# A change to a kernel

A Trainium2 kernel in raw Bass. Each change is traced through the code before it is run; then its result is given, and at the end why.

## The inputs

The reference program's inputs, by name, type and shape:

~~~text
L0_attn_x: float32 [4, 1024, 256]
L0_attn_Wq: float32 [256, 256]
L0_attn_Wk: float32 [256, 256]
L0_attn_Wv: float32 [256, 256]
L0_attn_Wo: float32 [256, 256]
L0_attn_quadrant_weights: float32 [4]
L0_ffn_fast_b: float32 [16, 16]
L0_ffn_w_fc: float32 [1024, 256]
L0_ffn_w_proj: float32 [256, 1024]
L0_ffn_u: float32 [1024, 16]
L0_ffn_v: float32 [16, 256]
L0_ffn_gate: float32 []
L1_attn_A: float32 [256, 16, 16]
L1_attn_Bm: float32 [256, 16]
L1_attn_Cm: float32 [256, 16]
L1_attn_Dm: float32 [256]
L1_attn_ln_w: float32 [256]
L1_attn_ln_b: float32 [256]
L1_attn_W_out: float32 [256, 256]
L1_attn_b_out: float32 [256]
L1_ffn_Wg: float32 [256, 16]
L1_ffn_bg: float32 [16]
L1_ffn_bias: float32 [16]
L1_ffn_W1: float32 [16, 256, 512]
L1_ffn_b1: float32 [16, 512]
L1_ffn_W2: float32 [16, 512, 256]
L1_ffn_b2: float32 [16, 256]
~~~

## The kernel

This version passes the check below. Parts that the changes do not touch are left out, as marked.

~~~python
from contextlib import ExitStack
import concourse.bass as bass
from concourse import mybir
F32 = mybir.dt.float32
BF16 = mybir.dt.bfloat16
F32R = mybir.dt.float32r
I32 = mybir.dt.int32
U32 = mybir.dt.uint32
ALU = mybir.AluOpType
ACT = mybir.ActivationFunctionType
AX = mybir.AxisListType.X
ds = bass.ds
P = 128
BATCH, SEQ, D = 4, 1024, 256
T = BATCH * SEQ
NT = T // P
DK = D // P
CT = 4
CW = CT * P
NC = T // CW
BANK = 512
EPS = 1e-5
H, HD = 16, 16
HH = HD // 2
HG = 4
# ... lines 26 to 35 left out
RING = 3
E = 16
EH = 512
EK = EH // P
MT = (2 * T + E * (P - 1)) // P
class ChunkNorm:
    def __init__(self, nc, sem, sbuf, stack, name, src):
        self.nc, self.src = nc, src
# ... lines 44 to 76 left out
def chunks(eng, body, first=False):
# ... lines 78 to 90 left out
class Count:
    def __init__(self, sem):
        self.sem, self.n = sem, 0
    def mark(self, ins):
        ins.then_inc(self.sem, 1)
        self.n += 1
    def wait(self, eng):
        eng.wait_ge(self.sem, self.n)
def transformer_kernel(nc, ins, out, stop="end"):
# ... lines 100 to 105 left out
    out_tiles = out_rows.rearrange("(t p) d -> p t d", p=P)
# ... lines 107 to 109 left out
    def sem(name):
        phase_sems.append(nc.alloc_semaphore(name))
        return phase_sems[-1]
# ... lines 113 to 115 left out
            def _(pool):
                nc.clear_and_free_semaphores(phase_sems)
        phase_sems.clear()
    def sbuf(stack, name, shape, dt=F32):
        return stack.enter_context(nc.sbuf_tensor(name, shape, dt))
    with outer:
        ps = outer.enter_context(nc.psum_tensor("ps", [P, 8, BANK], F32))
        X = sbuf(outer, "X", [P, NT, D])
        ident = sbuf(outer, "ident", [P, P])
        identb = sbuf(outer, "identb", [P, P], BF16)
        pqk = nc.dram_tensor("qk_parts", [2, PARTS, DK, P, T], BF16, kind="Internal").ap()
        mid = ExitStack()
        with mid:
            ffw = FeedForwardWeights(sbuf, mid)
            with ExitStack() as st:
# ... lines 131 to 133 left out
                def load_qk(sp, u, r):
                    b, g = u // UPB, u % UPB
                    for side, pairs in ((1, PAIR_Q), (0, PAIR_K)):
                        for j, part in enumerate(pairs):
                            src = pqk.rearrange("s a k p t -> s a (k p) t").rearrange("s a (g h c) t -> s a g c h t", h=HG, c=HD)
                            sp.dma_start(KQ[r][j * HD:(j + 1) * HD, side],
                                         src[1 - side, part, ds(g, 1), :, :, ds(SEQ * b, SEQ)].rearrange("g c h t -> (g c) h t")).then_inc(kq_loaded[r], 16)
                with ExitStack() as s1:
# ... lines 142 to 162 left out
                    stored = [sem(f"parts_stored{h}") for h in range(2)]
                    with nc.Block() as block:
# ... lines 165 to 172 left out
                            def body(c, h):
                                if isinstance(c, int) and c == NC - 2:
                                    for h2 in range(2):
                                        sp.wait_ge(stored[h2], 16 * (NC // 2))
                                    for u in range(2):
                                        load_qk(sp, u, u)
                                sp.wait_ge(lo_ready, 2 * DK * (c + 2))
                                sp.sem_inc(parts_turn, 1)
                                sp.dma_start(pqk[:, :, :, :, ds(CW * c, CW)].rearrange("s a k p n -> p (s a k) n"),
                                             parts[:, h].rearrange("p s a k n -> p (s a k) n")).then_inc(stored[h], 16)
# ... lines 183 to 186 left out
                        def _(pool):
# ... lines 188 to 190 left out
                            for m in (ident, identb):
                                nc.gpsimd.affine_select(out=m[:], in_=m[:], compare_op=ALU.not_equal, fill=1.0, base=0,
                                                        pattern=[[-1, P]], channel_multiplier=1).then_inc(id_ready, 1)
# ... lines 194 to 201 left out
                            def body(c, h):
                                if more(c, 2):
                                    norm.root(pool, c + 2, h)
                                for m in range(2 * DK):
                                    pool.wait_ge(mid_ready, 2 * DK * c + m + 1)
                                    nc.gpsimd.tensor_tensor(part(h, m, 2), rest[:, m], part(h, m, 1), op=ALU.subtract).then_inc(lo_ready, 1)
                            chunks(pool, body)
                        @block.vector
                        def _(dve):
# ... lines 211 to 215 left out
                            steps = Count(quad_steps)
# ... lines 217 to 249 left out
                            def body(c, h):
                                if more(c, 1):
                                    norm.apply(dve, c + 1, 1 - h, lambda k: xn[:, 1 - h, k])
                                if more(c, 2):
                                    stats(c + 2, h)
                                for m in range(2 * DK):
                                    dve.wait_ge(hi_ready, 2 * DK * c + m + 1)
                                    dve.wait_ge(lo_ready, 2 * DK * c + m + 1)
                                    nc.vector.tensor_tensor(rest[:, m], ps[:, 2 + m], part(h, m, 0), op=ALU.subtract).then_inc(rest_ready, 1)
                                if more(c, 1):
                                    low(c + 1, 1 - h)
# ... lines 261 to 330 left out
                        def _(sp):
                            sp.dma_start(out_tiles, tiles).then_inc(done, 16)
                            sp.wait_ge(done, 16)
# ... lines 334 to 348 left out
class FeedForwardWeights:
# ... lines 350 to 364 left out
        self.f_loaded, self.p_loaded, self.small_loaded, self.mags, self.steps = (
            sem(n) for n in ("wf_loaded", "wp_loaded", "lowrank_loaded", "ffn_mags", "ffn_steps"))
# ... lines 367 to 370 left out
        for dst, src in ((self.u, u), (self.fb, fb), (self.v, v), (self.gate, gate.partition_broadcast(P)), (self.wo, wo)):
# ... lines 372 to 379 left out
    def quantise(self, nc, pool, above):
        sc, steps = self.sc, Count(self.steps)
        def step(ins):
            steps.mark(ins)
            steps.wait(pool)
# ... lines 385 to 414 left out
            def _(pool):
                with pool.Fori(0, NC // 2) as i:
                    for h in range(2):
                        c = 2 * i + h
                        pool.wait_ge(at_tr, c + 1)
                        nc.gpsimd.tensor_copy(flat(stage[:, h]), flat(ATT[:, ds(CT * c, CT), :])).then_inc(staged, 1)
# ... lines 421 to 428 left out
                def body(c, h):
                    act.wait_ge(at_tr, c + 3)
                    nc.scalar.copy(flat(aT[0][:, h]), two(0)).then_inc(ah_ready, 1)
# ... lines 432 to 455 left out
                def body(c, h):
                    if more(c, 1):
                        low(c + 1, 1 - h)
                    dve.wait_ge(o_done, c + 1)
                    chunk = flat(X[:, ds(CT * c, CT), :])
                    nc.vector.tensor_tensor(chunk, two(2 + 2 * h), chunk, op=ALU.add).then_inc(o_added, 1)
# ... lines 462 to 518 left out
def feed_forward(nc, sem, sbuf, ps, X, ident, ffw):
    wfT, wpT, pscale = ffw.wfT, ffw.wpT, ffw.pscale
    with ExitStack() as st:
        with ExitStack() as s1:
# ... lines 523 to 534 left out
            with nc.Block() as block:
                @block.gpsimd
                def _(pool):
# ... lines 538 to 541 left out
                    def add(c):
# ... lines 543 to 545 left out
                    def body(c, h):
                        if not (isinstance(c, int) and c < 2):
                            add(c - 2)
                        if more(c, 2):
                            norm.root(pool, c + 2, h)
# ... lines 551 to 603 left out
                    def body(c, h):
                        for m in range(FK):
                            act.wait_ge(h_done, FK * c + m + 1)
                            act.wait_ge(s_ready, FK * c + m + 1)
                            nc.scalar.activation(relu[:, m % 2], ps[:, 2 + m % HB], ACT.Relu).then_inc(relu_ready, 1)
                            if m > 0:
                                sq_high(c, h, m - 1)
                        sq_high(c, h, FK - 1)
                        if more(c, 1):
                            high(c + 1, 1 - h)
# ... lines 614 to 624 left out
                    def body(c, h):
                        pe.wait_ge(xl_ready, c + 1)
                        for m in range(FK):
                            pe.wait_ge(relu_ready, FK * c + m + 1)
                            todo = [p for dk in range(DK) for p in split_products([w[:, dk, m * P:(m + 1) * P] for w in wfT], [x[:, h, dk] for x in xT])]
                            for j, (w, x) in enumerate(todo):
                                last = nc.tensor.matmul(ps[:, 2 + m % HB], w, x, start=(j == 0), stop=(j == len(todo) - 1))
                            last.then_inc(h_done, 1)
                        if more(c, 1):
                            turn(c + 1, 1 - h)
                        if not is_first(c):
                            outputs(c - 1, 1 - h)
# ... lines 637 to 647 left out
N = 16
GC = P // N
NG = D // GC
SLOT = 4
# ... lines 652 to 656 left out
def ssm(nc, sem, sbuf, ps, X, ident, a_in, bm_in, cm_in, dm_in, lnw_in, lnb_in, wout_in, bout_in, by_k):
    zline = nc.dram_tensor("toeplitz_lines", [D, 2 * P], F32, kind="Internal").ap()
    NB = NG // SLOT
    HS = SLOT // 2
    W = GC * NT
    with ExitStack() as st:
# ... lines 663 to 666 left out
        with ExitStack() as s0:
# ... lines 668 to 698 left out
            x_steps, hmz, xs_ready, g_done, g_steps, T_done, T_kept, ks_done, hs_ready, hm_ready, y_done, y_kept = (
# ... lines 700 to 704 left out
            stored = [sem(f"z_stored{z}") for z in range(2)]
            loaded = [[sem(f"t_loaded{z}{j}") for j in range(SLOT)] for z in range(2)]
# ... lines 707 to 727 left out
            with nc.Block() as block:
# ... lines 729 to 762 left out
                def _(pool):
# ... lines 764 to 770 left out
                    nc.gpsimd.affine_select(out=mask[:], in_=mask[:], compare_op=ALU.is_ge, fill=0.0, base=0,
                                            pattern=[[-N, GC]], channel_multiplier=1).then_inc(mz, 1)
                    pool.wait_ge(mz, 2)
                    nc.gpsimd.affine_select(out=mask[:], in_=mask[:], compare_op=ALU.is_ge, fill=0.0, base=N - 1,
                                            pattern=[[N, GC]], channel_multiplier=-1).then_inc(mask_ready, 1)
                    pool.wait_ge(t_steps, 1)
                    nc.gpsimd.affine_select(out=turned[:], in_=turned[:], compare_op=ALU.not_equal, fill=1.0, base=1 - P,
                                            pattern=[[1, P]], channel_multiplier=1).then_inc(t_steps, 1)
# ... lines 779 to 781 left out
                    def body(made, used):
# ... lines 783 to 797 left out
                        tiles = ds(NT // NB * b, NT // NB)
# ... lines 799 to 801 left out
                def _(dve):
# ... lines 803 to 830 left out
                    def keep_level(b, z, l):
                        m = 1 << l
                        for h in range(2):
                            if l <= LEVELS:
                                dve.wait_ge(lv[h], LV * b + l + 2)
                                src, dst = pair(0, h), of_pair(W1, h)
# ... lines 837 to 849 left out
                    def beside_first(l):
                        if l < NC:
                            norm.stats(dve, l, l % 2)
                        if 0 < l <= NC:
                            tiles = slice(CT * (l - 1), CT * l)
# ... lines 855 to 884 left out
                    def body(made, used):
                        if made is not None:
                            build(made[0])
                        for l in range(LEVELS + 2):
                            if made is not None:
                                keep_level(*made, l)
                            if used is not None:
                                recur(used[0], l)
                            else:
                                beside_first(l)
                    batches(dve, body)
                @block.scalar
                def _(act):
# ... lines 898 to 904 left out
                    def keep_level(b, z, l):
                        m = 1 << l
                        for h in range(2):
                            act.wait_ge(lv[h], LV * b + l + 2)
                            src, dst = pair(1, h), of_pair(W2, h)
# ... lines 910 to 927 left out
                    def body(made, used):
                        if made is not None:
                            b = made[0]
                            for h in range(2):
                                act.wait_ge(lv[h], LV * b + 1)
                                nc.scalar.copy(of_pair(W2, h)[:, :, P:2 * P], pair(1, h)[:, :, 0:P]).then_inc(w2r[h], 1)
                        for l in range(LEVELS + 2):
                            if made is not None:
                                keep_level(*made, l)
                            if used is not None:
                                recur(used[0], l)
                    batches(act, body)
                @block.tensor
                def _(pe):
# ... lines 942 to 964 left out
                    def recur(b, z, l):
# ... lines 966 to 975 left out
                        elif 2 + NS <= l < 4 + NS:
                            p = l - 2 - NS
                            if p == 0:
                                pe.wait_ge(y_kept, 2 * b + 2)
                            for j in slots(p):
                                pe.wait_ge(loaded[z][j], 16 * (b // 2) + 16)
# ... lines 982 to 1038 left out
        ssm_output(nc, sem, sbuf, ps, X, Y, ident, woT, lnwb, turned)
def toeplitz(line):
    a = line.rearrange("a c n -> (a c) n")
    return bass.AP(tensor=a.tensor, offset=a.offset, ap=[[1, P], *a.ap])
def ssm_output(nc, sem, sbuf, ps, X, Y, ident, woT, lnwb, turned):
    with ExitStack() as st:
        yn = sbuf(st, "yn", [P, 2, CT, D])
        gT = sbuf(st, "gT", [P, 2, DK, CW])
        norm = ChunkNorm(nc, sem, sbuf, st, "lny", Y)
        n_tr, g_ready, o_done, o_added = (sem("so_" + n) for n in ("n_tr", "g_ready", "done", "added"))
        with nc.Block() as block:
            @block.gpsimd
            def _(pool):
                norm.start(pool)
                for c in range(2):
                    norm.root(pool, c, c)
                def body(c, h):
                    if more(c, 2):
                        norm.root(pool, c + 2, h)
                chunks(pool, body)
            @block.vector
            def _(dve):
                dve.sem_inc(o_added, 2)
# ... lines 1062 to 1064 left out
                def body(c, h):
                    if more(c, 2):
                        norm.stats(dve, c + 2, h)
                    if more(c, 1):
                        if not is_first(c):
                            dve.wait_ge(n_tr, c)
                        norm.apply(dve, c + 1, 1 - h, lambda k: yn[:, 1 - h, k])
                    if not is_first(c):
                        add(c - 1, 1 - h)
                def add(c, h):
                    dve.wait_ge(o_done, c + 1)
                    chunk = X[:, ds(CT * c, CT), :].rearrange("p k d -> p (k d)")
                    nc.vector.tensor_tensor(chunk, ps[:, 4 + 2 * h:6 + 2 * h].rearrange("p a n -> p (a n)"), chunk, op=ALU.add).then_inc(o_added, 1)
# ... lines 1078 to 1080 left out
            def _(act):
                def body(c, h):
                    act.wait_ge(n_tr, c + 1)
                    act.wait_ge(o_added, c + 1)
                    for dk in range(DK):
                        nc.scalar.activation(gT[:, h, dk], ps[:, 2 * h + dk], ACT.Gelu, bias=lnwb[:, 1, dk:dk + 1], scale=lnwb[:, 0, dk:dk + 1]).then_inc(g_ready, 1)
                chunks(act, body)
            @block.tensor
            def _(pe):
# ... lines 1090 to 1097 left out
                def body(c, h):
                    if more(c, 1):
                        turn(c + 1, 1 - h)
                    pe.wait_ge(g_ready, DK * (c + 1))
                    pe.wait_ge(o_added, c + 1)
                    for k in range(CT):
                        for dk in range(DK):
                            last = nc.tensor.matmul(ps[:, 4 + 2 * h + k // 2, (k % 2) * D:(k % 2 + 1) * D], gT[:, h, dk, k * P:(k + 1) * P], woT[:, dk],
                                                    start=(dk == 0 and k % 2 == 0), stop=(dk == DK - 1), skip_group_check=True)
# ... lines 1107 to 1122 stand in the diff
            xT = sbuf(s0, "e_xT", [P, 2, DK, CW])
            wg = sbuf(s0, "wg", [P, DK, E])
            bgb = sbuf(s0, "bgb", [P, 2, E])
            b1r = sbuf(s0, "b1r", [E * EK, P])
            L, hot1, hot2, tmp, C = (sbuf(s0, "r_" + n, [P, NT, E]) for n in ("logits", "hot1", "hot2", "tmp", "sums"))
# ... lines 1128 to 1137 stand in the diff
            in_lane = sbuf(s0, "r_in_lane", [P, 2, PLACES, P], BF16)
            in_tile = sbuf(s0, "r_in_tile", [P, 2, PLACES, 2, MT], BF16)
            is_tile = sbuf(s0, "r_is_tile", [P, 2, PLACES, MT], BF16)
            tab = sbuf(s0, "r_tab", [P, MT])
            held = xT[:].rearrange("p h k n -> p (h k n)")[:, 0:MT * E].rearrange("p (m e) -> p m e", e=E)
            ended = sbuf(s0, "r_ended", [P, MT])
            ne = sbuf(s0, "r_ne", [P, 4, E])
            ni = sbuf(s0, "r_ni", [P, 2, E], I32)
            ei, ti = sbuf(s0, "r_ei", [P, E], I32), sbuf(s0, "r_ti", [P, MT], I32)
# ... lines 1147 to 1149 left out
            norm = ChunkNorm(nc, sem, sbuf, s0, "ln4", X)
            small, x_tr, xT_ready, lg_done, b1_tr, b1_kept, r_steps, r_exp, c_ready, c_done, iotas = (
                sem("r_" + n) for n in ("small_loaded", "x_tr", "xT_ready", "logits_done", "b1_tr", "b1_kept", "steps", "exp", "consts", "counted", "iotas"))
            hot_ready, gap_ready, one_hot, with_part, with_tile, summed = (sem("r_" + n) for n in ("hot_ready", "gap_ready", "one_hot", "with_part", "with_tile", "summed"))
            stored = [sem(f"r_stored{h}") for h in range(2)]
# ... lines 1155 to 1157 left out
            with nc.Block() as block:
                @block.sync
                def _(sp):
# ... lines 1161 to 1164 left out
                    for h in range(2):
                        sp.sem_inc(stored[h], 16)
                    for c in range(NC):
                        sp.wait_ge(norm.ready, c + 1)
                        sp.dma_start(xrows[CW * c:CW * (c + 1)].rearrange("(k p) d -> p k d", p=P), xc[:, c % 2]).then_inc(stored[c % 2], 16)
# ... lines 1170 to 1173 left out
                    for h in range(2):
                        sp.wait_ge(stored[h], 16 * (NC // 2 + 1))
                @block.gpsimd
                def _(pool):
                    nc.gpsimd.memset(ones[:], 1.0).then_inc(c_ready, 1)
                    pool.wait_ge(c_ready, 1)
                    nc.gpsimd.affine_select(out=before[:], in_=ones[:], compare_op=ALU.is_ge, fill=0.0, base=-1,
                                            pattern=[[1, P]], channel_multiplier=-1).then_inc(c_ready, 1)
# ... lines 1182 to 1189 stand in the diff
                    def body(c, h):
                        if more(c, 2):
                            norm.root(pool, c + 2, h)
# ... lines 1193 to 1199 stand in the diff
                def _(dve):
                    norm.stats(dve, 0, 0)
                    norm.stats(dve, 1, 1)
                    norm.apply(dve, 0, 0, lambda k: xc[:, 0, k])
                    def body(c, h):
                        if more(c, 2):
                            norm.stats(dve, c + 2, h)
                        if more(c, 1):
                            dve.wait_ge(x_tr, c + 1)
                            dve.wait_ge(stored[1 - h], 16 * ((c + 1) // 2) + 16)
                            norm.apply(dve, c + 1, 1 - h, lambda k: xc[:, 1 - h, k])
                    chunks(dve, body)
                    dve.wait_ge(b1_tr, 1)
                    nc.vector.tensor_copy(b1T[:], ps[:, 7, 0:E * EK]).then_inc(b1_kept, 1)
                    steps = Count(r_steps)
                    def step(ins):
                        steps.mark(ins)
# ... lines 1217 to 1225 stand in the diff
                    dve.wait_ge(lg_done, NC)
                    step(nc.vector.tensor_tensor(L[:], ps[:, 4].rearrange("p (t e) -> p t e", e=E), of_e(bgb[:, 0]), op=ALU.add))
                    step(nc.vector.tensor_tensor(L[:], L[:], of_e(bgb[:, 1]), op=ALU.add))
                    for s, hot in enumerate((hot1, hot2)):
                        step(nc.vector.reduce_max(top[:, s], L[:], AX))
                        step(nc.vector.tensor_tensor(tmp[:], L[:], of_t(top[:, s]), op=ALU.is_equal))
                        step(nc.vector.tensor_tensor(tmp[:], tmp[:], of_e(ef[:]), op=ALU.mult))
                        step(nc.vector.tensor_reduce(at[:, s], tmp[:], AX, ALU.min))
                        step(nc.vector.tensor_tensor(hot[:], of_t(at[:, s]), of_e(ef[:]), op=ALU.is_equal))
                        if s == 0:
                            step(nc.vector.scalar_tensor_tensor(L[:], hot[:], -3e38, L[:], op0=ALU.mult, op1=ALU.add))
                    nc.vector.tensor_tensor(chosen[:], hot1[:], hot2[:], op=ALU.add).then_inc(hot_ready, 1)
# ... lines 1238 to 1252 left out
                    while d < E:
                        steps.mark(nc.vector.tensor_tensor(ne[:, y, d:E], ne[:, x, d:E], ne[:, x, 0:E - d], op=ALU.add))
# ... lines 1255 to 1259 left out
                    step(nc.vector.tensor_tensor(S[:], a[:], tot, op=ALU.subtract))
                    step(nc.vector.tensor_tensor(S[:], S[:], pre, op=ALU.add))
                    step(nc.vector.tensor_tensor(S[:], S[:], of_e(ne[:, 3]), op=ALU.add))
# ... lines 1263 to 1269 stand in the diff
                    step(nc.vector.tensor_copy(at2[:], split[:]))
                    def rows(n, s, i):
                        dve.wait_ge(summed, n + 1)
                        some = slice(i, i + PLACES)
                        nc.vector.tensor_tensor(is_tile[:, s], tile_no[:].unsqueeze(1).broadcast_to([P, PLACES, MT]),
                                                at2[:, 0, s, some].unsqueeze(2).broadcast_to([P, PLACES, MT]), op=ALU.is_equal).then_inc(one_hot, 1)
                        nc.vector.tensor_tensor(in_lane[:, s], lane[:].unsqueeze(1).broadcast_to([P, PLACES, P]),
                                                at2[:, 1, s, some].unsqueeze(2).broadcast_to([P, PLACES, P]), op=ALU.is_equal).then_inc(one_hot, 1)
                    places(rows)
                    step(nc.vector.tensor_tensor(held, ne[:, x].unsqueeze(1).broadcast_to([P, MT, E]), tf[:].unsqueeze(2).broadcast_to([P, MT, E]), op=ALU.is_le))
# ... lines 1280 to 1282 left out
                    step(nc.vector.tensor_scalar(ex[:, 2], ex[:, 1], 1.0, None, ALU.add))
                    step(nc.vector.reciprocal(weight[:, 0], ex[:, 2]))
                    step(nc.vector.tensor_tensor(weight[:, 1], ex[:, 1], weight[:, 0], op=ALU.mult))
# ... lines 1286 to 1292 stand in the diff
                        act.wait_ge(x_tr, c + 2)
                        nc.scalar.copy(xT[:, h].rearrange("p k n -> p (k n)"), ps[:, 2 * h:2 * h + 2].rearrange("p a n -> p (a n)")).then_inc(xT_ready, 1)
                    chunks(act, body)
                    act.wait_ge(gap_ready, 1)
                    nc.scalar.activation(ex[:, 1], ex[:, 0], ACT.Exp).then_inc(r_exp, 1)
                    def parts(n, s, i):
                        act.wait_ge(one_hot, 2 * n + 1)
                        nc.scalar.activation(in_tile[:, s, :, 0], is_tile[:, s], ACT.Copy, scale=part_no[:]).then_inc(with_part, 1)
                    places(parts)
                @block.tensor
                def _(pe):
                    pe.wait_ge(small, 64)
                    nc.tensor.transpose(ps[:, 7, 0:E * EK], b1r[:], ident[0:E * EK, 0:E * EK]).then_inc(b1_tr, 1)
                    pe.sem_inc(x_tr, 1)
# ... lines 1307 to 1313 left out
                    def body(c, h):
                        if more(c, 1):
                            turn(c + 1, 1 - h)
                        pe.wait_ge(xT_ready, c + 1)
                        for k in range(CT):
                            for dk in range(DK):
                                last = nc.tensor.matmul(ps[:, 4, ds(E * (CT * c + k), E)], xT[:, h, dk, k * P:(k + 1) * P], wg[:, dk],
                                                        start=(dk == 0), stop=(dk == DK - 1), skip_group_check=True)
                        last.then_inc(lg_done, 1)
# ... lines 1323 to 1328 left out
                    pe.sem_inc(summed, 2)
                    def add(n, s, i):
# ... lines 1331 to 1333 left out
                        for j in range(PLACES):
                            last = nc.tensor.matmul(ps[:, 0, 0:2 * MT], in_lane[:, s, j], in_tile[:, s, j].rearrange("p a m -> p (a m)"),
                                                    start=(n == 0 and j == 0), stop=(n == 2 * NT // PLACES - 1 and j == PLACES - 1))
                        last.then_inc(summed, 1)
                    places(add)
        with ExitStack() as s1:
            AHEAD = 4
            xin = sbuf(s1, "e_xin", [P, AHEAD, D])
            xT = sbuf(s1, "e_xinT", [P, 2, DK, P])
            w1 = sbuf(s1, "e_w1", [P, 2, DK, EH])
            hT = sbuf(s1, "e_hiddenT", [P, 2, EK, P])
# ... lines 1345 to 1379 stand in the diff
                    def fetch(k, r):
                        pool.wait_ge(xt_done, k + 1)
                        pool.sem_inc(fetch_turn, 1)
                        nc.gpsimd.tensor_copy(index[:, r:r + 1], token[:, ds(k, 1)]).then_inc(index_ready, 1)
# ... lines 1384 to 1390 stand in the diff
                        z = r % 2
                        act.wait_ge(xt_done, k + AHEAD + 1)
                        nc.scalar.copy(xT[:, z].rearrange("p k n -> p (k n)"), ps[:, XT_BANK[z], 0:D]).then_inc(xt_kept, 1)
                        if not is_first(k):
                            half(k - 1, 1 - z)
                        if not (isinstance(k, int) and k == MT - 1):
                            first_weights(k + 1, 1 - z)
                    def first_weights(k, z):
                        e = of_tile(act, k)
                        nc.scalar.copy(w1[:, z].rearrange("p k h -> p (k h)"), W1[:, ds(e, 1)].rearrange("p a k h -> p (a k h)")).then_inc(w1_kept, 1)
                    def half(k, z):
                        e = of_tile(act, k)
                        act.wait_ge(ht_done, k + 1)
                        for j in range(HK):
                            nc.scalar.activation(hT[:, z, j], ps[:, HA_BANK[z], j * P:(j + 1) * P], ACT.Relu, bias=b1T[:, ds(EK * e + j, 1)]).then_inc(hta_kept, 1)
                    act.wait_ge(w_loaded[0], 16 * NC)
                    first_weights(0, 0)
                    tiles(act, body)
                    half(MT - 1, (MT - 1) % 2)
                @block.vector
                def _(dve):
                    def outputs(k, r):
# ... lines 1413 to 1419 stand in the diff
                        e = of_tile(dve, k)
                        dve.wait_ge(ht_done, k + 1)
                        for j in range(HK, EK):
                            nc.vector.tensor_scalar(hT[:, z, j], ps[:, HB_BANK[z], (j - HK) * P:(j - HK + 1) * P], b1T[:, ds(EK * e + j, 1)], 0.0, ALU.add, ALU.max).then_inc(htb_kept, 1)
                        if is_first(k):
                            dve.wait_ge(b2_loaded, 16)
                        else:
                            outputs(k - 1, r - 1)
# ... lines 1428 to 1430 left out
                def _(pe):
                    def turn_x(k, r):
                        z = r % 2
                        pe.wait_ge(x_loaded[r], 16 * (k // AHEAD) + 16)
                        for dk in range(DK):
                            last = nc.tensor.transpose(ps[:, XT_BANK[z], dk * P:(dk + 1) * P], xin[:, r, dk * P:(dk + 1) * P], ident[:])
                        last.then_inc(xt_done, 1)
                    def second(k, z):
                        e = of_tile(pe, k)
                        pe.wait_ge(y_kept, k + 1)
                        pe.wait_ge(hta_kept, HK * (k + 1))
                        pe.wait_ge(htb_kept, HK * (k + 1))
                        for j in range(EK):
                            last = nc.tensor.matmul(ps[:, Y_BANK[z], 0:D], hT[:, z, j], W2[:, ds(e, 1), j, :].rearrange("p a d -> p (a d)"), start=(j == 0), stop=(j == EK - 1))
                        last.then_inc(m2_done, 1)
                    def body(k, r):
                        z = r % 2
                        pe.wait_ge(w1_kept, k + 1)
                        pe.wait_ge(xt_kept, k + 1)
# ... lines 1450 to 1454 left out
                        last.then_inc(ht_done, 1)
                        if not (isinstance(k, int) and k == MT - 1):
                            turn_x(k + 1, (r + 1) % AHEAD)
                        if not is_first(k):
                            second(k - 1, 1 - z)
                    pe.sem_inc(y_kept, 2)
                    pe.wait_ge(w_loaded[1], 16 * NC)
                    turn_x(0, 0)
# ... lines 1463 to 1507 stand in the diff
    PR = sbuf(stack, "PR", [P, 2, HG, SEQ])
    VO = sbuf(stack, "VO", [P, KT, HG, 2 * HD])
    OT = sbuf(stack, "OT", [P, SEQ])
# ... lines 1511 to 1519 left out
    row_loaded = [sem(f"row_loaded{r}") for r in range(RING)]
# ... lines 1521 to 1525 left out
    order = [(h, q, k) for h in range(HG) for q in range(QT) for k in range(QC)]
# ... lines 1527 to 1532 left out
    place = {event: e for e, event in enumerate(events)}
# ... lines 1534 to 1546 left out
    with nc.Block() as block:
        @block.vector
        def _(dve):
# ... lines 1550 to 1569 left out
            def heads_out(u, r):
                for k in range(2):
# ... lines 1572 to 1576 left out
                    nc.vector.tensor_tensor(
                        V[:, ds(QT * b + QT // 2 * k, QT // 2), ds(HG * HD * g, HG * HD)].rearrange("p q (h c) -> p q h c", h=HG),
                        o[:, :, :, 0:HD], rec[:, k].unsqueeze(3).broadcast_to([P, QT // 2, HG, HD]), op=ALU.mult).then_inc(att_steps, 1)
# ... lines 1580 to 1625 left out
        def _(pool):
            nc.gpsimd.memset(KQ[RING - 1][KROWS:AROWS, 0].rearrange("p h n -> p (h n)"), 1.0).then_inc(ones_ready, 1)
            pool.wait_ge(ones_ready, 1)
            pool.wait_ge(ready, 1)
            def unit(at):
# ... lines 1631 to 1633 left out
                pool.sem_inc(vo_turn, 1)
# ... lines 1635 to 1661 left out
        def _(pe):
            def bank_read(u, e):
                while True:
# ... lines 1665 to 1667 left out
                    kind, t = events[e]
# ... lines 1669 to 1767 left out
~~~

## The check

Each version is built for the chip and then run in the instruction-level simulator with its race detector on. The run must end, and the outputs must be finite and agree with the reference within bounds. A version can fail by a data race, a semaphore race, a deadlock, NaN or inf, wrong values, a read of memory that it has not written, or a refusal by the build. The simulator fills memory that was never written with NaN and refuses most reads of bytes that still belong to an earlier tile.

## Change 1, to the kernel above

~~~diff
--- before.py
+++ after.py
@@ -1107,16 +1107,17 @@
                     last.then_inc(o_done, 1)
                 chunks(pe, body)
 def moe(nc, sem, sbuf, ps, X, ident, out_tiles, wg_in, bg_in, bias_in, w1_in, b1_in, w2_in, b2_in):
+    FREE = -(-MT // NT) * NT
     xrows = nc.dram_tensor("expert_inputs", [T, D], F32, kind="Internal").ap()
-    ysort = nc.dram_tensor("outputs_by_expert", [MT * P, D], F32, kind="Internal").ap()
+    y_rows = nc.dram_tensor("expert_outputs", [FREE * P + 2 * T, D], F32, kind="Internal").ap()
     with ExitStack() as st:
         W1 = sbuf(st, "eW1", [P, E, DK, EH])
         W2 = sbuf(st, "eW2", [P, E, EK, D])
         b1T = sbuf(st, "b1T", [P, E * EK])
-        slot = sbuf(st, "slot", [P, 2, NT], U32)
         weight = sbuf(st, "weight", [P, 2, NT])
         owner = sbuf(st, "owner", [P, MT], I32)
-        token = sbuf(st, "token", [P, MT], U32)
+        token = sbuf(st, "token", [P, MT], I32)
+        y_row = sbuf(st, "y_row", [P, MT], I32)
         w_loaded = [sem(f"e_w_loaded{q}") for q in range(2)]
         with ExitStack() as s0:
             xc = sbuf(s0, "e_xn", [P, 2, CT, D])
@@ -1128,10 +1129,11 @@
             top, at = (sbuf(s0, "r_" + n, [P, 2, NT]) for n in ("top", "at"))
             ex = sbuf(s0, "r_exp", [P, 3, NT])
             PLACES = 8
-            ai, pi, ci = (sbuf(s0, "r_" + n, [P, w], I32) for n, w in (("ai", P), ("pi", 1), ("ci", NT)))
+            ai, pi, ci = (sbuf(s0, "r_" + n, [P, w], I32) for n, w in (("ai", P), ("pi", 1), ("ci", 2 * NT)))
+            oi, own = sbuf(s0, "r_oi", [P, MT], I32), sbuf(s0, "r_own", [P, MT])
             lane = sbuf(s0, "r_lane", [P, P], BF16)
             tile_no = sbuf(s0, "r_tile_no", [P, MT], BF16)
-            part_no, token_tile = sbuf(s0, "r_part_no", [P, 1]), sbuf(s0, "r_token_tile", [P, NT], BF16)
+            part_no, row_tile = sbuf(s0, "r_part_no", [P, 1]), sbuf(s0, "r_row_tile", [P, 2, NT], BF16)
             place = sbuf(s0, "r_place", [P, 2, NT], I32)
             split = sbuf(s0, "r_split", [P, 2, 2, NT], I32)
             at2 = sbuf(s0, "r_at2", [P, 2, 2, NT], BF16)
@@ -1182,8 +1184,9 @@
                     nc.gpsimd.iota(ei[:], pattern=[[1, E]], base=-E, channel_multiplier=0).then_inc(iotas, 1)
                     nc.gpsimd.iota(ti[:], pattern=[[1, MT]], base=0, channel_multiplier=0).then_inc(iotas, 1)
                     nc.gpsimd.iota(ai[:], pattern=[[1, P]], base=0, channel_multiplier=0).then_inc(iotas, 1)
+                    nc.gpsimd.iota(oi[:], pattern=[[P, MT]], base=0, channel_multiplier=1).then_inc(iotas, 1)
                     nc.gpsimd.iota(pi[:], pattern=[[1, 1]], base=0, channel_multiplier=1).then_inc(iotas, 1)
-                    nc.gpsimd.iota(ci[:], pattern=[[1, NT]], base=0, channel_multiplier=0).then_inc(iotas, 1)
+                    nc.gpsimd.iota(ci[:], pattern=[[1, 2 * NT]], base=FREE, channel_multiplier=0).then_inc(iotas, 1)
                     norm.start(pool)
                     for c in range(2):
                         norm.root(pool, c, c)
@@ -1193,7 +1196,7 @@
                     chunks(pool, body)
                     def tiles(n, s, i):
                         pool.wait_ge(one_hot, 2 * n + 1)
-                        nc.gpsimd.tensor_tensor(in_tile[:, s, :, 1], is_tile[:, s], token_tile[:, i:i + PLACES].unsqueeze(2).broadcast_to([P, PLACES, MT]),
+                        nc.gpsimd.tensor_tensor(in_tile[:, s, :, 1], is_tile[:, s], row_tile[:, s, i:i + PLACES].unsqueeze(2).broadcast_to([P, PLACES, MT]),
                                                 op=ALU.mult).then_inc(with_tile, 1)
                     places(tiles)
                 @block.vector
@@ -1217,9 +1220,10 @@
                         steps.wait(dve)
                     of_e = lambda v: v.unsqueeze(1).broadcast_to([P, NT, E])
                     of_t = lambda v: v.unsqueeze(2).broadcast_to([P, NT, E])
-                    dve.wait_ge(iotas, 5)
-                    for dst, src in ((lane, ai), (tile_no, ti), (part_no, pi), (token_tile, ci)):
+                    dve.wait_ge(iotas, 6)
+                    for dst, src in ((lane, ai), (tile_no, ti), (part_no, pi), (own, oi)):
                         steps.mark(nc.vector.tensor_copy(dst[:], src[:]))
+                    steps.mark(nc.vector.tensor_copy(row_tile[:].rearrange("p s t -> p (s t)"), ci[:]))
                     steps.mark(nc.vector.tensor_copy(ef[:], ei[:]))
                     step(nc.vector.tensor_copy(tf[:], ti[:]))
                     dve.wait_ge(small, 64)
@@ -1263,7 +1267,6 @@
                     for s, hot in enumerate((hot1, hot2)):
                         step(nc.vector.tensor_tensor(tmp[:], hot[:], S[:], op=ALU.mult))
                         step(nc.vector.reduce_sum(at[:, s], tmp[:], AX))
-                    steps.mark(nc.vector.tensor_copy(slot[:], at[:]))
                     step(nc.vector.tensor_copy(place[:], at[:]))
                     steps.mark(nc.vector.tensor_scalar(split[:, 0], place[:], P.bit_length() - 1, None, ALU.arith_shift_right))
                     step(nc.vector.tensor_scalar(split[:, 1], place[:], P - 1, None, ALU.bitwise_and))
@@ -1286,7 +1289,10 @@
                     dve.wait_ge(summed, 2 + 2 * NT // PLACES)
                     step(nc.vector.tensor_copy(tab[:], ps[:, 0, 0:MT]))
                     step(nc.vector.scalar_tensor_tensor(tab[:], ps[:, 0, MT:2 * MT], float(P), tab[:], op0=ALU.mult, op1=ALU.add))
-                    step(nc.vector.tensor_copy(token[:], tab[:]))
+                    step(nc.vector.scalar_tensor_tensor(own[:], tab[:], 0.0, own[:], op0=ALU.is_equal, op1=ALU.mult))
+                    step(nc.vector.tensor_tensor(tab[:], tab[:], own[:], op=ALU.add))
+                    step(nc.vector.tensor_copy(y_row[:], tab[:]))
+                    step(nc.vector.tensor_scalar(token[:], y_row[:], T - 1, None, ALU.bitwise_and))
                 @block.scalar
                 def _(act):
                     def body(c, h):
@@ -1345,35 +1351,30 @@
             y = sbuf(s1, "e_y", [P, 2, D])
             b2b = sbuf(s1, "b2b", [P, E, D])
             index = sbuf(s1, "e_index", [P, AHEAD], U32)
-            index_ready, fetch_turn = sem("e_index_ready"), sem("e_x_turn")
+            y_index = sbuf(s1, "e_y_index", [P, 2], U32)
+            index_ready, y_index_ready, fetch_turn = sem("e_index_ready"), sem("e_y_index_ready"), sem("e_x_turn")
             x_loaded = [sem(f"e_x_loaded{r}") for r in range(AHEAD)]
             stored = [sem(f"e_y_stored{z}") for z in range(2)]
-            b2_loaded, w1_kept, xt_done, xt_kept, ht_done, hta_kept, htb_kept, m2_done, y_kept, y_turn = (
-                sem("e_" + n) for n in ("b2_loaded", "w1_kept", "xt_done", "xt_kept", "ht_done", "hta_kept", "htb_kept", "m2_done", "y_kept", "y_turn"))
+            b2_loaded, w1_kept, xt_done, xt_kept, ht_done, hta_kept, htb_kept, m2_done, y_kept = (
+                sem("e_" + n) for n in ("b2_loaded", "w1_kept", "xt_done", "xt_kept", "ht_done", "hta_kept", "htb_kept", "m2_done", "y_kept"))
             assert AHEAD % 2 == 0
+            FIRST = AHEAD + 1
             XT_BANK, HA_BANK, HB_BANK, Y_BANK = (0, 7), (1, 2), (3, 4), (5, 6)
             HK = EK // 2
             of_tile = lambda eng, k: eng.value_load(owner[0:1, ds(k, 1)] if not isinstance(k, int) else owner[0:1, k:k + 1], min_val=0, max_val=E - 1)
             def tiles(eng, body):
-                body(0, 0)
-                with eng.Fori(0, (MT - 1) // AHEAD) as i:
-                    for r in range(1, AHEAD + 1):
+                turns = (MT - 1 - FIRST) // AHEAD
+                for k in range(FIRST):
+                    body(k, k % AHEAD)
+                with eng.Fori(0, turns) as i:
+                    for r in range(FIRST, FIRST + AHEAD):
                         body(AHEAD * i + r, r % AHEAD)
-                for k in range((MT - 1) // AHEAD * AHEAD + 1, MT):
+                for k in range(FIRST + turns * AHEAD, MT):
                     body(k, k % AHEAD)
             with nc.Block() as block:
                 @block.sync
                 def _(sp):
-                    def store(k, r):
-                        sp.wait_ge(y_kept, k + 3)
-                        sp.sem_inc(y_turn, 1)
-                        sp.dma_start(ysort[ds(P * k, P), :], y[:, r % 2]).then_inc(stored[r % 2], 16)
                     sp.dma_start(b2b[:], b2_in.partition_broadcast(P)).then_inc(b2_loaded, 16)
-                    for z in range(2):
-                        sp.sem_inc(stored[z], 16)
-                    tiles(sp, store)
-                    for z in range(2):
-                        sp.wait_ge(stored[z], 16 * ((MT - z + 1) // 2 + 1))
                 @block.gpsimd
                 def _(pool):
                     pool.sem_inc(xt_done, AHEAD)
@@ -1384,7 +1385,22 @@
                         pool.wait_ge(index_ready, k + 1)
                         pool.sem_inc(fetch_turn, 1)
                         nc.gpsimd.indirect_dma_start(xin[:, r], None, xrows, bass.IndirectOffsetOnAxis(ap=index[:, r:r + 1], axis=0)).then_inc(x_loaded[r], 16)
-                    tiles(pool, fetch)
+                    def scatter(k, z):
+                        pool.wait_ge(y_kept, k + 3)
+                        pool.sem_inc(fetch_turn, 1)
+                        nc.gpsimd.tensor_copy(y_index[:, z:z + 1], y_row[:, ds(k, 1)]).then_inc(y_index_ready, 1)
+                        pool.wait_ge(y_index_ready, k + 1)
+                        pool.sem_inc(fetch_turn, 1)
+                        nc.gpsimd.indirect_dma_start(y_rows, bass.IndirectOffsetOnAxis(ap=y_index[:, z:z + 1], axis=0), y[:, z], None).then_inc(stored[z], 16)
+                    def body(k, r):
+                        fetch(k, r)
+                        if not isinstance(k, int) or k >= FIRST:
+                            scatter(k - FIRST, (r + 1) % 2)
+                    tiles(pool, body)
+                    for k in range(MT - FIRST, MT):
+                        scatter(k, k % 2)
+                    for z in range(2):
+                        pool.wait_ge(stored[z], 16 * ((MT - z + 1) // 2))
                 @block.scalar
                 def _(act):
                     def body(k, r):
@@ -1413,7 +1429,8 @@
                         z = r % 2
                         e = of_tile(dve, k)
                         dve.wait_ge(m2_done, k + 1)
-                        dve.wait_ge(stored[z], 16 * (k // 2) + 16)
+                        if not isinstance(k, int) or k >= 2:
+                            dve.wait_ge(stored[z], 16 * (k // 2))
                         nc.vector.tensor_tensor(y[:, z], ps[:, Y_BANK[z], 0:D], b2b[:, ds(e, 1), :].rearrange("p a d -> p (a d)"), op=ALU.add).then_inc(y_kept, 1)
                     def body(k, r):
                         z = r % 2
@@ -1463,45 +1480,46 @@
                     tiles(pe, body)
                     second(MT - 1, (MT - 1) % 2)
         with ExitStack() as s2:
-            RING = 4
-            got = sbuf(s2, "e_got", [P, RING, 2, D])
-            place = sbuf(s2, "e_place", [P, 2, 2, RING], U32)
-            place_ready, fetch_turn = sem("e_place_ready"), sem("e_fetch_turn")
-            fetched = [sem(f"e_fetched{r}") for r in range(RING)]
-            added, out_turn, out_stored = sem("e_added"), sem("out_turn"), sem("out_stored")
+            LOADED = 4
+            got = sbuf(s2, "e_got", [P, LOADED, 2, CT, D])
+            w = sbuf(s2, "e_weight", [P, 2, 2, CT])
+            loaded = [sem(f"e_y_loaded{r}") for r in range(LOADED)]
+            load_turn, w_ready, added, out_turn, out_stored = (sem(n) for n in ("e_load_turn", "e_w_ready", "e_added", "out_turn", "out_stored"))
             with nc.Block() as block:
-                @block.gpsimd
-                def _(pool):
-                    pool.sem_inc(added, 2 * RING)
-                    with pool.Fori(0, NT // RING // 2) as i2:
-                        for h in range(2):
-                            i = 2 * i2 + h
-                            pool.wait_ge(added, 2 * RING * i + 2)
-                            nc.gpsimd.tensor_copy(place[:, h], slot[:, :, ds(RING * i, RING)]).then_inc(place_ready, 1)
-                            pool.wait_ge(place_ready, i + 1)
-                            for r in range(RING):
-                                pool.wait_ge(added, 2 * (RING * i + r) + 2)
-                                pool.sem_inc(fetch_turn, 1)
-                                for s in range(2):
-                                    nc.gpsimd.indirect_dma_start(got[:, r, s], None, ysort, bass.IndirectOffsetOnAxis(ap=place[:, h, s, r:r + 1], axis=0)).then_inc(fetched[r], 16)
+                @block.sync
+                def _(sp):
+                    sp.sem_inc(added, 2 * CT * LOADED)
+                    with sp.Fori(0, NC // LOADED) as i:
+                        for r in range(LOADED):
+                            c = LOADED * i + r
+                            sp.wait_ge(added, 2 * CT * (c + 1))
+                            for s in range(2):
+                                sp.sem_inc(load_turn, 1)
+                                sp.dma_start(got[:, r, s], y_rows[ds(FREE * P + s * T + CW * c, CW), :].rearrange("(k p) d -> p k d", p=P)).then_inc(loaded[r], 16)
                 @block.vector
                 def _(dve):
-                    with dve.Fori(0, NT // RING) as i:
-                        for r in range(RING):
-                            t = RING * i + r
-                            dve.wait_ge(fetched[r], 32 * i + 32)
-                            row = X[:, ds(t, 1), :].rearrange("p a d -> p (a d)")
+                    with dve.Fori(0, NC // LOADED) as i:
+                        for r in range(LOADED):
+                            c = LOADED * i + r
+                            n = 2 * CT * (c + LOADED)
+                            dve.wait_ge(added, n)
+                            dve.sem_inc(load_turn, 1)
+                            nc.vector.tensor_copy(w[:, r % 2], weight[:, :, ds(CT * c, CT)]).then_inc(w_ready, 1)
+                            dve.wait_ge(w_ready, c + 1)
+                            dve.wait_ge(loaded[r], 32 * i + 32)
                             for s in range(2):
-                                nc.vector.scalar_tensor_tensor(row, got[:, r, s], weight[:, s, ds(t, 1)], row, op0=ALU.mult, op1=ALU.add).then_inc(added, 1)
+                                for k in range(CT):
+                                    row = X[:, ds(CT * c + k, 1), :].rearrange("p a d -> p (a d)")
+                                    nc.vector.scalar_tensor_tensor(row, got[:, r, s, k], w[:, r % 2, s, k:k + 1], row, op0=ALU.mult, op1=ALU.add).then_inc(added, 1)
                                 if s == 0:
-                                    dve.wait_ge(added, 2 * t + 2 * RING + 1)
-                @block.sync
-                def _(sp):
-                    with sp.Fori(0, NT // RING) as i:
-                        sp.wait_ge(added, 2 * RING * (i + 2))
-                        sp.sem_inc(out_turn, 1)
-                        sp.dma_start(out_tiles[:, ds(RING * i, RING), :], X[:, ds(RING * i, RING), :]).then_inc(out_stored, 16)
-                    sp.wait_ge(out_stored, 16 * (NT // RING))
+                                    dve.wait_ge(added, n + CT)
+                @block.scalar
+                def _(act):
+                    with act.Fori(0, NC) as c:
+                        act.wait_ge(added, 2 * CT * (c + 1 + LOADED))
+                        act.sem_inc(out_turn, 1)
+                        act.dma_start(out_tiles[:, ds(CT * c, CT), :], X[:, ds(CT * c, CT), :]).then_inc(out_stored, 16)
+                    act.wait_ge(out_stored, 16 * NC)
 def attention(nc, sem, stack, sbuf, ps, ident, identb, KQ, kq_loaded, load_qk, V, ffw):
     KQ.append(sbuf(stack, f"KQ{RING - 1}", [P, 2, HG, SEQ], BF16))
     kept = sbuf(stack, "ffn_above", [P, FH])
~~~

### Trace

1. Hunks. Constants: MT = (8192 + 2032) // 128 = 79, NT = 32, NC = 8, T = 4096, FREE = 96.
- Hunk 1: `y_rows` [12288 + 8192, 256] replaces `ysort`; `slot` goes; `token` becomes I32; new `y_row`.
- Hunk 2: `ci` widens to 64; new `oi`, `own`, `row_tile` [P, 2, NT] BF16.
- Hunk 3: a sixth iota `oi`; `ci` starts at 96.
- Hunk 4: `tiles` multiplies by `row_tile[:, s, ...]`.
- Hunk 5: `iotas` wait 6; copies into `own`, `row_tile`.
- Hunk 6: the `slot` copy is removed.
- Hunk 7: `own`, `tab`, `y_row`, `token` from bank 0.
- Hunk 8: `y_index`, `y_index_ready`, FIRST = 5, new `tiles`; the SP store and the priming of `stored` go.
- Hunk 9: `scatter` on GpSimd.
- Hunk 10: the DVE wait on `stored` changes.
- Hunk 11: final phase: SP loads `got`, DVE adds through `w`, ScalarE stores.

2. Row arithmetic. `row_tile[s, t]` = 96 + 32s + t, from 96 to 159, exact in BF16. For a filled place `tab` = 128(96 + 32s + t) + p = 12288 + 4096s + token. An empty place sums to 0, so `own` keeps `oi` = 128m + p there, at most 10111, below 12288. Filled places give `is_equal` false and `own` 0. Indices within one scatter are unique. 12288 = 3·4096, so `bitwise_and` with 4095 recovers the token; empty places fetch a row below 4096, and the stores cover all 4096 rows of `xrows`. The final loads read rows 12288 to 20479, each (s, token) pair scattered once. Values agree.

3. `iotas`. Six increments, one wait for 6, which is the full count. `own` and `row_tile` are marked, and the `step` on `tf` waits for all marks. GpSimd reads `row_tile` after `one_hot`, which DVE raises later. The removed `slot` copy took only a mark with it. The four new DVE ops each go through `step`; `bitwise_and` has I32 in and out. `y_index` is U32 copied from I32 values below 2^24. Closed by `step` and the block end.

4. `tiles`. turns = 73 // 4 = 18. Static k = 0..4; the loop gives k = 4i + r with r = 5..8, so 5..76; tail 77, 78. `r % AHEAD` equals k % 4. In `scatter(k - 5, (r + 1) % 2)`: k = 5, r = 1, z = 0 for tile 0; k = 6, z = 1 for tile 1. Parity matches. The body scatters tiles 0..73, the tail 74..78.

5. Deadlock? `fetch(k)` waits `xt_done >= k + 1`, primed with 4, so it needs `turn_x(k - 4)`. `scatter(k - 5)` needs `y_kept >= k - 2`, primed with 2, so `outputs(k - 5)`. That runs in DVE body k-4 and needs `second(k - 5)` in PE body k-4, after `turn_x(k - 3)`, whose fetch was issued earlier. `outputs(j)` waits for scatter j-2, issued in pool body j+3, before scatter j in body j+5. `second(j)` needs `outputs(j - 2)`. No cycle.

6. `stored` counts. `outputs(2)` waits `stored[0] >= 16`, scatter 0; `outputs(3)` waits `stored[1] >= 16`; `outputs(78)` waits 16·39, scatters 0..76 even. DVE body 5 in the loop calls `outputs(4i + 4, 0)`, waiting 16(2i + 2). Final waits: z = 0, 16·40 for 40 even tiles; z = 1, 16·39. Scatter j+2 is issued only after `outputs(j + 2)`, which waited for scatter j, so one DMA is in flight per semaphore.

7. `y_index[:, z]` reuse. Can the copy for tile j overwrite the index of scatter j-2 still in flight? `pool.wait_ge(y_kept, k + 3)` means `outputs(j)` finished, and that instruction followed `dve.wait_ge(stored[z], 16 * (k // 2))`. The chain closes it. `pool.wait_ge(y_index_ready, k + 1)` orders copy before DMA, one increment per scatter. Two scatters write disjoint rows of `y_rows`: filled rows are distinct pairs and spare rows differ in m. `fetch_turn` has no waiter in the printed lines.

8. Final phase, `added`. SP primes 32. Each chunk adds 8. SP before chunk c waits 8(c + 1): c = 0..3 need 8..32, met by the priming. c = 4 needs 40 = 32 + 8, all of chunk 0, which frees `got[:, 0]`; c = 7 needs 64, chunk 3. DVE waits n = 8(c + 4): c = 0 needs 32, so DVE increments nothing before the priming lands; c = 7 needs 88, chunks 0..6 complete. That covers the reuse of `w[:, r % 2]`. ScalarE waits 8(c + 5): c = 0 needs 40, c = 7 needs 96, the total. Each threshold has one set of increments that can meet it, because the priming precedes all DVE increments and the DVE queue is FIFO, as the Trainium skill page "PSUM — Partial Sum Buffer" states.

9. Same-engine hazards on DVE. `w` is a pointer scalar written by the previous op; `dve.wait_ge(w_ready, c + 1)` orders it. The four ops with s = 0 touch four different rows of `X`. `dve.wait_ge(added, n + CT)` sits under `if s == 0` after the k loop, so the s = 1 ops read rows after all four writes: 36 for c = 0. All operands start at partition 0.

10. `loaded[r]`. Two DMAs per trip share it and the wait is 32i + 32, the full count. Could trip 1 fill the count for trip 0? Its DMAs issue only after `added >= 8(c + 1)`, which follows DVE's passing of the trip 0 wait. No overlap.

11. Space. `got` is 4·2·4·256·4 = 32768 bytes, up from 8192. Live with it: `W1` 65536, `W2` 65536, `X` 32768, identities 768, small tensors near 1500: about 198,900 bytes against roughly 212,992, a margin near 14 KiB. The s1 phase holds about 35 KiB in the printed tensors in the same place. Whether `mid` tensors remain live is in lines left out. The s0 phase grows by about 950 bytes less 256; its total cannot be formed. Semaphores: one more in s1, one more in s2.

12. Operands. The indirect DMA is on GpSimd, with offset on the destination and an SBUF source, FP32 to FP32. ScalarE issues a plain HWDGE DMA with a register offset. Rows of `y_rows` below 12288 stay partly unwritten and are never read. The DRAM write-to-read order between s1 and s2 rests on the final `stored` waits and the block end.

13. Weighing. No step led to a fault. The riskiest new access is the rewrite of `y_index[:, z]` and `y[:, z]` against an in-flight scatter, closed by `dve.wait_ge(stored[z], 16 * (k // 2))` with `pool.wait_ge(y_kept, k + 3)`. Remaining doubt lies in SBUF space and register use in the omitted lines. The forecast is a pass.

Verdict before the run: it passes the check (chance of passing: 72 in 100).

### Result

The version passed the check.

## Why change 1 passed

A near version failed with a data race:

~~~text
RaceCondition: Single-core race (core 0)
WRITE(expert_outputs) without proper synchronization with prior op WRITE(expert_outputs) that updates e_y_stored0 to 576, but this WRITE only waited on e_y_stored0 >= 560 since its last clear or decrement (10 increments before that are not counted). Both are SDMA packets (numbered per (queue, engine) ring, over the whole run, in the order their producers registered them): prior is packets on SWDGE queue 0 (qPoolDynamic) engines 5,6,7,8,9,10,11,12,13,14,15 (#154 on engine 0); current is packets on SWDGE queue 0 (qPoolDynamic) engines 0,1,2,3,4,5,6,7,8,9,10,11,12,13,14,15 (#156 on engine 0): the [cut]
[cut]
~~~

From that version to this one (the hunks that bear on the fault; 2 others are left out):

~~~diff
--- before.py
+++ after.py
@@ -1108,6 +1108,7 @@
                 chunks(pe, body)
 def moe(nc, sem, sbuf, ps, X, ident, out_tiles, wg_in, bg_in, bias_in, w1_in, b1_in, w2_in, b2_in):
+    FREE = -(-MT // NT) * NT
     xrows = nc.dram_tensor("expert_inputs", [T, D], F32, kind="Internal").ap()
-    y_rows = nc.dram_tensor("expert_outputs", [(1 + 2) * T, D], F32, kind="Internal").ap()
+    y_rows = nc.dram_tensor("expert_outputs", [FREE * P + 2 * T, D], F32, kind="Internal").ap()
     with ExitStack() as st:
         W1 = sbuf(st, "eW1", [P, E, DK, EH])
@@ -1183,6 +1185,7 @@
                     nc.gpsimd.iota(ti[:], pattern=[[1, MT]], base=0, channel_multiplier=0).then_inc(iotas, 1)
                     nc.gpsimd.iota(ai[:], pattern=[[1, P]], base=0, channel_multiplier=0).then_inc(iotas, 1)
+                    nc.gpsimd.iota(oi[:], pattern=[[P, MT]], base=0, channel_multiplier=1).then_inc(iotas, 1)
                     nc.gpsimd.iota(pi[:], pattern=[[1, 1]], base=0, channel_multiplier=1).then_inc(iotas, 1)
-                    nc.gpsimd.iota(ci[:], pattern=[[1, 2 * NT]], base=NT, channel_multiplier=0).then_inc(iotas, 1)
+                    nc.gpsimd.iota(ci[:], pattern=[[1, 2 * NT]], base=FREE, channel_multiplier=0).then_inc(iotas, 1)
                     norm.start(pool)
                     for c in range(2):
@@ -1218,6 +1221,6 @@
                     of_e = lambda v: v.unsqueeze(1).broadcast_to([P, NT, E])
                     of_t = lambda v: v.unsqueeze(2).broadcast_to([P, NT, E])
-                    dve.wait_ge(iotas, 5)
-                    for dst, src in ((lane, ai), (tile_no, ti), (part_no, pi)):
+                    dve.wait_ge(iotas, 6)
+                    for dst, src in ((lane, ai), (tile_no, ti), (part_no, pi), (own, oi)):
                         steps.mark(nc.vector.tensor_copy(dst[:], src[:]))
                     steps.mark(nc.vector.tensor_copy(row_tile[:].rearrange("p s t -> p (s t)"), ci[:]))
@@ -1287,4 +1290,6 @@
                     step(nc.vector.tensor_copy(tab[:], ps[:, 0, 0:MT]))
                     step(nc.vector.scalar_tensor_tensor(tab[:], ps[:, 0, MT:2 * MT], float(P), tab[:], op0=ALU.mult, op1=ALU.add))
+                    step(nc.vector.scalar_tensor_tensor(own[:], tab[:], 0.0, own[:], op0=ALU.is_equal, op1=ALU.mult))
+                    step(nc.vector.tensor_tensor(tab[:], tab[:], own[:], op=ALU.add))
                     step(nc.vector.tensor_copy(y_row[:], tab[:]))
                     step(nc.vector.tensor_scalar(token[:], y_row[:], T - 1, None, ALU.bitwise_and))
~~~

The weakest place is the destination of `scatter` in `y_rows`. Scatters of neighbouring tiles alternate between `stored[0]` and `stored[1]`. Through `dve.wait_ge(stored[z], 16 * (k // 2))` and `pool.wait_ge(y_kept, k + 3)`, scatter k is ordered after scatter k-2, not after k-1. The Trainium skill page "DMA: Bandwidth & Descriptors" states the rule: sharing a queue does not order two DMAs, a wait on the completion semaphore does. Neighbouring scatters must therefore write disjoint rows.

An empty place sums to 0 in `tab`. The lines `scalar_tensor_tensor(own[:], tab[:], 0.0, own[:], op0=ALU.is_equal, op1=ALU.mult)` and `tensor_tensor(tab[:], tab[:], own[:], op=ALU.add)` give it its own row 128m + p from `oi`, at most 10111. `base=FREE` puts filled rows at 12288 and above, clear of those.

The near version has no `own`, so every empty place points at row 0; no printed hunk between the two versions changes a wait on `stored` or `y_kept`. In the message 576 = 16·36 is the 36th scatter on `e_y_stored0`, tile 70, and 560 = 16·35 covers tiles through 68. The second writer is likely tile 71, which knows only the 560 that `outputs(70)` waited for; the shared row is likely row 0. With `base=NT` the filled rows there start at 4096, so no result needs that row. The chip was not run.

The trace in hindsight. Steps 2 and 7 decided it: "filled rows are distinct pairs and spare rows differ in m". Step 13 ranked `y_index` riskiest, but the near version failed on shared rows.

Step 11 is false three times. "one more in s1, one more in s2": both counts are unchanged (`y_index_ready` added, `y_turn` removed; s2 has 9 before and after). "about 35 KiB": 36,888 bytes, 36 KiB. "about 950 bytes less 256": 824 in s0, 1140 with `y_row`.

Distinct filled places in step 2 rested on left-out lines, and steps 3 and 12 assumed that the block end orders phases. The result settles the space and register doubts.

To carry over. When a plain store becomes an indirect scatter on alternating semaphores, work out the row index that padding places receive. Check that it is unique within one DMA and differs between scatters that no wait orders.
